# A change to a kernel

A Trainium2 kernel in Tile. Each change is traced through the code before it is run; then its result is given, and at the end why.

## The reference

~~~python
import numpy as np
import jax
import jax.numpy as jnp
def _softmax(x, axis=-1):
    return jax.nn.softmax(x, axis=axis)
def _gelu(x):
    return jax.nn.gelu(x, approximate=True)
def _silu(x):
    return jax.nn.silu(x)
def _sigmoid(x):
    return jax.nn.sigmoid(x)
def _layernorm(x, axis=-1, eps=1e-05):
    m = jnp.mean(x, axis=axis, keepdims=True)
    v = jnp.var(x, axis=axis, keepdims=True)
    return (x - m) / jnp.sqrt(v + eps)
def _scatter_add(tgt, idx, src, axis=0):
    return tgt.at[idx].add(src)
def _segment_sum(src, seg, n):
    return jax.ops.segment_sum(src, seg, n)
kernel_name = 'mk_gnn_preln_d1_gnn_r8_5a7bb6'
def setup_inputs(seed: int=0):
    np.random.seed(seed)
    _w = jnp.asarray
    def _rec_inputs():
        import jax
        import jax.numpy as jnp
        _gk = jax.random.key(seed)
        x = 0.0001712 + 1 * jax.random.normal(jax.random.fold_in(_gk, 1), (12500, 16), jnp.float32)
        src = jax.random.randint(jax.random.fold_in(_gk, 2), (400000,), 0, 12500, jnp.int32)
        dst = jax.random.randint(jax.random.fold_in(_gk, 3), (400000,), 0, 12500, jnp.int32)
        _o = jnp.argsort(dst, stable=True)
        src = src[_o]
        dst = dst[_o]
        edge_attr_8 = 0.000714719 + 1.00021 * jax.random.normal(jax.random.fold_in(_gk, 11), (400000, 8), jnp.float32)
        return (x, src, dst, edge_attr_8)
    x, src, dst, edge_attr_8 = _rec_inputs()
    def _L0_gnn_setup():
        import jax, jax.numpy as jnp
        import numpy as np
        N_NODES = 6250
        N_EDGES = 50000
        D = 16
        E_FEAT = 8
        N_LAYERS = 3
        BN_EPS = 1e-05
        def _nnconv(x, src, dst, edge_attr, ew, eb, rw, rb):
            W = (edge_attr @ ew + eb).reshape(edge_attr.shape[0], x.shape[1], rw.shape[1])
            xj = x[src]
            msg = jnp.einsum('ei,eio->eo', xj, W)
            agg = jax.ops.segment_sum(msg, dst, num_segments=x.shape[0])
            return agg + x @ rw + rb
        def _batchnorm(x, gamma, beta):
            mean = jnp.mean(x, axis=0)
            var = jnp.mean(jnp.square(x - mean), axis=0)
            return (x - mean) * jax.lax.rsqrt(var + BN_EPS) * gamma + beta
        key = jax.random.key(seed)
        ks = jax.random.split(key, 12)
        x = jax.random.normal(ks[0], (N_NODES, D), dtype=jnp.float32)
        edge_index = jax.random.randint(ks[1], (2, N_EDGES), 0, N_NODES, dtype=jnp.int64)
        edge_attr = jax.random.normal(ks[2], (N_EDGES, E_FEAT), dtype=jnp.float32)
        s = 0.1
        edge_w = jax.random.normal(ks[3], (N_LAYERS, E_FEAT, D * D), dtype=jnp.float32) * s
        edge_b = jax.random.normal(ks[4], (N_LAYERS, D * D), dtype=jnp.float32) * s
        root_w = jax.random.normal(ks[5], (N_LAYERS, D, D), dtype=jnp.float32) * s
        root_b = jax.random.normal(ks[6], (N_LAYERS, D), dtype=jnp.float32) * s
        bn_gamma = jnp.ones((N_LAYERS - 1, D), dtype=jnp.float32)
        bn_beta = jnp.zeros((N_LAYERS - 1, D), dtype=jnp.float32)
        pred_w = jax.random.normal(ks[7], (D, D), dtype=jnp.float32) * s
        pred_b = jax.random.normal(ks[8], (D,), dtype=jnp.float32) * s
        return {'x': x, 'edge_index': edge_index, 'edge_attr': edge_attr, 'edge_w': edge_w, 'edge_b': edge_b, 'root_w': root_w, 'root_b': root_b, 'bn_gamma': bn_gamma, 'bn_beta': bn_beta, 'pred_w': pred_w, 'pred_b': pred_b}
    _L0_gnn_all = _L0_gnn_setup()
    _L0_gnn_in = {k: v for k, v in _L0_gnn_all.items() if k in ('edge_w', 'edge_b', 'root_w', 'root_b', 'bn_gamma', 'bn_beta', 'pred_w', 'pred_b')}
    del _L0_gnn_all
    return {'x': x, 'src': src, 'dst': dst, 'edge_attr_8': edge_attr_8, 'L0_gnn_edge_w': _L0_gnn_in['edge_w'], 'L0_gnn_edge_b': _L0_gnn_in['edge_b'], 'L0_gnn_root_w': _L0_gnn_in['root_w'], 'L0_gnn_root_b': _L0_gnn_in['root_b'], 'L0_gnn_bn_gamma': _L0_gnn_in['bn_gamma'], 'L0_gnn_bn_beta': _L0_gnn_in['bn_beta'], 'L0_gnn_pred_w': _L0_gnn_in['pred_w'], 'L0_gnn_pred_b': _L0_gnn_in['pred_b']}
def reference(x, src, dst, edge_attr_8, L0_gnn_edge_w, L0_gnn_edge_b, L0_gnn_root_w, L0_gnn_root_b, L0_gnn_bn_gamma, L0_gnn_bn_beta, L0_gnn_pred_w, L0_gnn_pred_b):
    import jax
    import jax.numpy as jnp
    def _L0_gnn_ref(x, edge_index, edge_attr, edge_w, edge_b, root_w, root_b, bn_gamma, bn_beta, pred_w, pred_b):
        import jax, jax.numpy as jnp
        import numpy as np
        N_NODES = 6250
        N_EDGES = 50000
        D = 16
        E_FEAT = 8
        N_LAYERS = 3
        BN_EPS = 1e-05
        def _nnconv(x, src, dst, edge_attr, ew, eb, rw, rb):
            W = (edge_attr @ ew + eb).reshape(edge_attr.shape[0], x.shape[1], rw.shape[1])
            xj = x[src]
            msg = jnp.einsum('ei,eio->eo', xj, W)
            agg = jax.ops.segment_sum(msg, dst, num_segments=x.shape[0])
            return agg + x @ rw + rb
        def _batchnorm(x, gamma, beta):
            mean = jnp.mean(x, axis=0)
            var = jnp.mean(jnp.square(x - mean), axis=0)
            return (x - mean) * jax.lax.rsqrt(var + BN_EPS) * gamma + beta
        src, dst = (edge_index[0], edge_index[1])
        h = x
        for i in range(N_LAYERS - 1):
            h = _nnconv(h, src, dst, edge_attr, edge_w[i], edge_b[i], root_w[i], root_b[i])
            h = _batchnorm(h, bn_gamma[i], bn_beta[i])
            h = jax.nn.relu(h)
        h = _nnconv(h, src, dst, edge_attr, edge_w[-1], edge_b[-1], root_w[-1], root_b[-1])
        h = jax.nn.relu(h)
        return h @ pred_w + pred_b
    edge_index = jnp.stack([src, dst])
    h = jnp.maximum(_layernorm(x, axis=-1), 0.0)
    x = x + _L0_gnn_ref(h, edge_index, edge_attr_8, L0_gnn_edge_w, L0_gnn_edge_b, L0_gnn_root_w, L0_gnn_root_b, L0_gnn_bn_gamma, L0_gnn_bn_beta, L0_gnn_pred_w, L0_gnn_pred_b)
    return x
_drawn_inputs = setup_inputs
def setup_inputs(seed=0):
    import zlib
    import numpy as np
    out = dict(_drawn_inputs(seed))
    spreads = {'L0_gnn_bn_gamma': (1.0, 0.2), 'L0_gnn_bn_beta': (0.0, 0.1)}
    factors = {'L0_gnn_root_b': 7.314}
    for name, (base, spread) in spreads.items():
        noise = np.random.default_rng([zlib.crc32(name.encode()), seed]).standard_normal(out[name].shape)
        drawn = base * np.exp(spread * noise) if base else spread * noise
        out[name] = jnp.asarray(drawn.astype(out[name].dtype))
    for name, factor in factors.items():
        out[name] = (out[name] * factor).astype(out[name].dtype)
    return out
~~~

## The kernel

This version passes the check below. Parts that the changes do not touch are left out, as marked.

~~~python
from contextlib import ExitStack
import concourse.bass as bass
import concourse.tile as tile
from concourse import mybir
from concourse.bass import ds
from concourse.masks import make_identity
from concourse._compat import with_exitstack
FP = mybir.dt.float32
BF = mybir.dt.bfloat16
F16 = mybir.dt.float16
FR = mybir.dt.float32r
F8 = mybir.dt.float8e4
# ... lines 13 to 15 left out
AX = mybir.AxisListType
DVE = mybir.EngineType.DVE
PSUM = bass.MemoryType.PSUM
DRAM = bass.MemoryType.DRAM
P = 128
TU = 14
W = 64
BP = 125
CB = 4
RB = 25
Q = 4
QC = 4
ROOT = 32
QB = 3
NBKT = 33
BP2 = 17
NT = NBKT + 1
NH = 17
BH, BL = 4, 9
REC = 28
PG_STEP = 7
FINE = (0, 2)
SPREAD = 24
# ... lines 39 to 45 stand in the diff
@with_exitstack
def kernel_body(
    ctx: ExitStack,
    tc: tile.TileContext,
    x: bass.AP,
# ... lines 51 to 62 left out
):
    nc = tc.nc
    N, D = x.shape
    E, F = edge_attr.shape
    L = edge_w.shape[0]
    FD = F * D
    NC = N // BP
    NB = NC // CB
    EPS = 1e-5
    PQ = P // Q
    CQ = NC // Q
    STEPS = [(c, min(QC, CQ - c)) for c in range(0, CQ, QC)]
    UE = P * TU
    NBU = 2 * GROUPS
# ... lines 77 to 79 left out
    NU = NBU + NPU + (1 if TAIL else 0)
    assert N == BP * CB * NB and FD == P and NC == QB * NBKT + 1
    assert E == E0 + NPU * UE + TAIL * P and 4 * BH * W <= 1024
    const = ctx.enter_context(tc.tile_pool(name="const", bufs=1))
    dram = ctx.enter_context(tc.tile_pool(name="dram", bufs=1, space=DRAM))
    ident = const.tile([P, P], FP, name="ident")
    make_identity(nc, ident)
    def iota(name, shape, pattern, dtype, base=0, mult=0):
# ... lines 88 to 102 left out
    hx = const.tile([ROOT + D, N + W], FP, name="hx")
    hT = hx[:D]
    nodes = hx[:, :N].rearrange("d (p c) -> d p c", c=NC)
    h3 = const.tile([BP, NC, 3, D], BF, name="h3")
# ... lines 107 to 111 left out
    miscs = const.tile([P, GROUPS], I32, name="miscs")
    ctrl = const.tile([P, 2 * NU + 4], I32, name="ctrl")
    base_of, more_of, turns_of = 0, NU, 2 * NU
    ew = const.tile([FD, L, D], FP, name="ew")
    eb = const.tile([D, L, D], FP, name="eb")
    whole_w = const.tile([ROOT + D, L, PQ], FP, name="whole_w")
    gamma = const.tile([P, L - 1], FP, name="gamma")
    beta = const.tile([P, L - 1], FP, name="beta")
    alike = const.tile([P, Q, PQ], FP, name="alike")
    pw = const.tile([P, Q, D], FP, name="pw")
    pb = const.tile([P, D], FP, name="pb")
    tables = [dram.tile([N, D], FP, name=f"table{i}") for i in range(L)]
    halves = [(0, NH, NH), (NH, NT, NT - NH - 1)]
    sel_d = [[dram.tile([BP, QB, n, P], F8, name=f"sel{g}_{k}")
              for k, (_, _, n) in enumerate(halves)] for g in range(GROUPS)]
    seg_d = [dram.tile([P, NT, W], BF, name=f"seg{g}") for g in range(GROUPS)]
    attr_d = [dram.tile([P, NT, F], FP, name=f"attr{g}") for g in range(GROUPS)]
    spread = [g >= GROUPS - SPREAD for g in range(GROUPS)]
    SLOTS = W * NT
    spread_d = [[dram.tile([SLOTS + 1, ROW], FP, name=f"spread{g}_{s}") for s in range(2)]
                if spread[g] else None for g in range(GROUPS)]
    zeros_d = dram.tile([SLOTS, ROW], FP, name="zeros")
    v_d = [dram.tile([NBKT, P], F16, name=f"v{g}") for g in range(GROUPS)]
    x_rows = x.rearrange("(p c) d -> p c d", c=NC)
    out_rows = out.rearrange("(p c) d -> p c d", c=NC)
# ... lines 137 to 147 left out
    def to_root(pool, ps, layer, b):
        rows = pool.tile([BP, CB, D], FP, name="root_rows", bufs=2)
        nc.sync.dma_start(rows, tables[layer].rearrange("(p c) d -> p c d", c=NC)[
            :, b * CB:(b + 1) * CB, :])
        pr = ps.tile([ROOT + D, CB, BP], FP, name="pr", tag="pt", bufs=2)
        for j in range(CB):
            nc.tensor.matmul(pr[ROOT:, j, :], rows[:, j, :], ident[:BP, :BP], start=True,
# ... lines 155 to 157 left out
    def split(rows, rest, c0, c1):
        r = rows[:, c0:c1, :]
        rest = rest[:, c0:c1, :]
        nc.scalar.copy(h3[:, c0:c1, 0, :], r)
        nc.vector.tensor_sub(rest, r, h3[:, c0:c1, 0, :])
        nc.scalar.copy(h3[:, c0:c1, 1, :], rest)
        nc.vector.tensor_sub(h3[:, c0:c1, 2, :], rest, h3[:, c0:c1, 1, :])
    def row_blocks():
        return [slice(c, c + RB) for c in range(0, NC, RB)]
    def write_table(rows, layer, cs):
        nc.sync.dma_start(tables[layer].rearrange("(p c) d -> p c d", c=NC)[:, cs, :],
                          rows[:, cs, :])
# ... lines 170 to 173 left out
    nc.gpsimd.memset(beta, 0.0)
    nc.gpsimd.memset(pw, 0.0)
    nc.scalar.copy(whole_w[:D, :, :D], ident[:D, :D].unsqueeze(1).to_broadcast([D, L, D]))
    with tc.tile_pool(name="first", bufs=1) as first, \
            tc.tile_pool(name="psf", bufs=2, space=PSUM) as psf:
        dsts = first.tile([P, NU, TU], I32, name="dsts")
        whole = NBU + NPU
        cut = whole // 2
        nc.sync.dma_start(dsts[:, :cut, :], dst_u[:, :cut, :])
        nc.scalar.dma_start(dsts[:, cut:whole, :], dst_u[:, cut:, :])
        if TAIL:
            nc.sync.dma_start(dsts[:, whole, :TAIL], dst_tail)
        xt = first.tile([BP, NC, D], FP, name="xt")
# ... lines 187 to 191 left out
        with nc.allow_non_contiguous_dma(reason="small weights"):
# ... lines 193 to 196 left out
            for j in range(Q):
                at = slice(j * PQ, j * PQ + D)
                nc.scalar.dma_start(gamma[at], bn_gamma.rearrange("l o -> o l"))
                nc.scalar.dma_start(beta[at], bn_beta.rearrange("l o -> o l"))
                nc.scalar.dma_start(pw[at, j], pred_w)
            nc.scalar.dma_start(pb, pred_b.rearrange("(a o) -> a o", a=1).broadcast_to([P, D]))
        zeros = first.tile([W, NT * ROW], FP, name="zeros_s")
# ... lines 204 to 206 left out
        nc.vector.memset(alike, 0.0)
        for j in range(Q):
            nc.vector.tensor_add(alike, alike, ident[:, j * PQ:(j + 1) * PQ].unsqueeze(
                1).to_broadcast([P, Q, PQ]))
        nc.gpsimd.affine_select(out=above, in_=ones, pattern=[[1, P]], base=0,
                                channel_multiplier=-1, compare_op=ALU.is_gt, fill=0.0)
        nc.vector.scalar_tensor_tensor(tri, ident, -4096.0, above, ALU.mult, ALU.add)
        to = first.tile([P, NU, TU], FP, name="to")
        nc.vector.tensor_copy(to[:, :whole, :], dsts[:, :whole, :])
# ... lines 216 to 248 left out
        stat = first.tile([BP, NC], FP, name="stat")
        rstd = first.tile([BP, NC], FP, name="rstd")
        sq = first.tile([BP, NC, D], FP, name="sq")
# ... lines 252 to 269 left out
    class Sort:
# ... lines 271 to 275 left out
        def start(self):
            pool, us, g = self.pool, self.us, self.g
            ext, bkt, _, _ = self.nums
# ... lines 279 to 317 left out
        def ranks(self, s):
# ... lines 319 to 334 left out
            pm = self.ps.tile([P, 2, TU + 1], FP, name="pm", tag="pt", bufs=2)
# ... lines 336 to 341 left out
        def places(self):
            pool, us, rank = self.pool, self.us, self.rank
            _, _, row, col = self.nums
            flat = [P, 2, TU]
            over, pm = self.over, self.pm
            bad = badu[:, 2 * self.g:2 * self.g + 2]
            nc.vector.tensor_scalar(bad, pm[:, :, TU], float(W), BAD, ALU.is_gt, ALU.mult)
            if self.spread:
# ... lines 350 to 354 left out
                far = pool.tile(flat, FP, name="far", bufs=2)
# ... lines 356 to 368 left out
            far = pool.tile(flat, FP, name="far", bufs=2)
# ... lines 370 to 391 left out
        def scatter(self):
            def one(s, t):
# ... lines 394 to 398 left out
        def pick(self, half):
            pool = self.pool
            flat = slice(half, 2 * TU, 2)
# ... lines 402 to 408 left out
            rec = self.rec[:, flat].rearrange("p t (b c) -> p t b c", c=2)
            for b in range(BL):
                nc.vector.tensor_tensor(
                    pd[:, :, b], self.dig[:, flat, b].unsqueeze(2).to_broadcast(shape), rec,
                    ALU.mult)
            self.ops = getattr(self, "ops", []) + [(oh, pd)]
        def move(self, half):
            pool = self.pool
            if half == 0:
                self.moved = self.ps.tile([P, 2, 512], FP, name="moved")
# ... lines 419 to 436 left out
        def keep(self):
# ... lines 438 to 454 left out
            nc.vector.scalar_tensor_tensor(v, blk, float(P), lo, ALU.mult, ALU.add)
            nc.vector.tensor_sub(v, v, firsts[:, :NT])
            nc.vector.scalar_tensor_tensor(miscs[:, g:g + 1], lo[:, NBKT:], float(NC),
                                           blk[:, NBKT:], ALU.mult, ALU.add)
            pv = self.ps.tile([NBKT, P], FP, name="pv", tag="pt", bufs=2)
# ... lines 460 to 465 left out
            for t0, t1, _ in halves:
# ... lines 467 to 472 left out
        def selectors(self, k):
            pool, g = self.pool, self.g
            t0, _, n = halves[k]
            vb = pool.tile([BP, n, P], F16, name="vb", tag="vb", bufs=1)
            nc.sync.dma_start(
                vb.rearrange("p t s -> p (t s)"),
                v_d[g][t0:t0 + n, :].rearrange("t s -> (t s)").rearrange(
                    "(a n) -> a n", a=1).broadcast_to([BP, n * P]))
            for q in range(QB):
                sel = pool.tile([BP, n, P], BF, name="sel_k", tag="sel_k", bufs=2)
                nc.vector.tensor_scalar(sel, vb, lanes[:BP, q:q + 1], None, ALU.is_equal)
                sel8 = pool.tile([BP, n, P], F8, name="sel8", tag="sel8", bufs=2)
                nc.scalar.activation(sel8, sel, AF.Copy, saturate=False)
                nc.sync.dma_start(sel_d[g][k][:, q], sel8)
    def numbers(pool, g0, g1):
        n = (g1 - g0) * 2
        shape = [P, n, TU]
# ... lines 490 to 502 left out
        floor_over(lo, s, tmp, NC)
        nc.vector.scalar_tensor_tensor(blk, lo, -float(NC), s, ALU.mult, ALU.add)
        floor_over(bkt, blk, tmp, QB)
        floor_over(s, bkt, tmp, BL)
        nc.vector.scalar_tensor_tensor(col, s, -float(BL), bkt, ALU.mult, ALU.add)
        nc.vector.tensor_scalar(row, s, float(W), 4096.0, ALU.mult, ALU.add)
        units = slice(2 * g0, 2 * g1)
        nc.vector.scalar_tensor_tensor(
            bkt, wide[:, units].unsqueeze(2).to_broadcast(shape), BAD, bkt, ALU.mult, ALU.add)
# ... lines 512 to 515 left out
    def outer(z, attr, feats):
        T = z.shape[1]
        nc.vector.tensor_mul(
            z[:, :, :F, :],
            attr.unsqueeze(3).to_broadcast([P, T, F, D]),
            feats.unsqueeze(2).to_broadcast([P, T, F, D]),
        )
    class Layer:
        def __init__(self, layer, pool, ps, first):
            self.layer, self.pool, self.ps, self.first = layer, pool, ps, first
            self.later = []
        def new(self):
            return self.ps.tile([P, 2, FD + D], FP, name="sums", bufs=1 if self.first else 3)
        def pt(self, shape, name):
            return self.ps.tile(shape, FP, name=name, tag="pt", bufs=2)
        def add(self, sums, at_of, n, parts=1):
            layer, pool = self.layer, self.pool
            s = pool.tile([P, FD + D], FP, name="s", bufs=2)
            st = pool.tile([P, 2, P], FP, name="st", bufs=2)
            nc.scalar.copy(s[:n], sums[:n, 0])
            if parts == 2:
                nc.vector.tensor_add(s[:n], s[:n], sums[:n, 1])
            def turn():
                pt = self.pt([P, 2, P], "pst")
                nc.tensor.transpose(pt[:, 0, :n], s[:n, :FD], ident[:n, :n])
                nc.tensor.transpose(pt[:D, 1, :n], s[:n, FD:], ident[:n, :n])
                nc.scalar.copy(st[:, 0, :n], pt[:, 0, :n])
                nc.scalar.copy(st[:D, 1, :n], pt[:D, 1, :n])
            def put():
                po = self.pt([D, P], "po")
                nc.tensor.matmul(po[:, :n], ew[:, layer, :], st[:, 0, :n], start=True, stop=False)
                nc.tensor.matmul(po[:, :n], eb[:, layer, :], st[:D, 1, :n], start=False,
                                 stop=True)
                for k, at in enumerate(at_of()):
                    window = hT[:, ds(at, W)]
                    nc.vector.tensor_add(window, window, po[:, k * W:(k + 1) * W])
            return [turn, put]
        def bases(self, u, n):
            _, values = nc.values_load_multi_w_load_instructions(
                ctrl[0:1, base_of + u:base_of + u + n], engines=[DVE], min_val=0, max_val=N - 1,
                skip_runtime_bounds_check_because=IN_RANGE)
            return values
        def gather(self, z, idx):
            nc.gpsimd.indirect_dma_start(
                out=z, out_offset=None, in_=tables[self.layer],
                in_offset=bass.IndirectOffsetOnAxis(ap=idx, axis=0))
    class Selected:
        def __init__(self, lay, g, j, mates):
            self.lay, self.g, self.j, self.mates = lay, g, j, mates
# ... lines 565 to 569 left out
            self.fine = not lay.first and j in FINE
        def load(self):
            lay, g, pool = self.lay, self.g, self.lay.pool
            if self.j == 0:
                self.mates["attr"] = pool.tile([P, NT, F], FP, name="attr", bufs=2)
                nc.sync.dma_start(self.mates["attr"], attr_d[g])
            a, b = self.a - self.t0, self.b - self.t0
            n = min(self.b, NBKT) - self.a
            self.sel = pool.tile([BP, QB, n, P], F8, name="sel", tag="sel", bufs=2 if lay.first else 3)
# ... lines 579 to 587 stand in the diff
            self.px = lay.ps.tile([P, nt, 3, D], FP, name="px", bufs=2 if lay.first else 3)
            for t in range(nt):
                for q in range(QB):
                    nc.tensor.matmul(
                        self.px[:, t].rearrange("p s d -> p (s d)"),
# ... lines 593 to 595 left out
        def multiply(self):
            nt = self.px.shape[1]
            self.z = z = self.lay.pool.tile([P, nt, F + 1, D], FP, name="z", tag="z",
                                            bufs=3 if self.lay.first else 5)
            nc.vector.tensor_reduce(z[:, :, F, :], self.px.rearrange("p t s d -> p t d s"),
                                    AX.X, ALU.add)
            outer(z, self.mates["attr"][:, self.a:self.a + nt, :], z[:, :, F])
            if self.b == NT:
                far = self.mates["far"]
                outer(far, self.mates["attr"][:, NBKT:, :], far[:, :, F])
            if self.fine:
                self.z2 = self.lay.pool.tile([P, self.b - self.a, 2, FD + D], FR, name="z2",
                                             tag="z2", bufs=2)
                nc.scalar.copy(self.z2[:, :, 0, :], z.rearrange("p t f d -> p t (f d)"))
        def refine(self):
            self.seg = self.lay.masks[self.fine].pop(0)
            self.lay.masks[self.fine].append(self.seg)
            for s in range(2):
                rows = slice(s * W, (s + 1) * W)
                nc.scalar.copy(self.seg[rows, :self.b - self.a, s], self.segb[rows])
            if self.fine:
                nc.vector.tensor_sub(self.z2[:, :, 1, :],
                                     self.z.rearrange("p t f d -> p t (f d)"),
                                     self.z2[:, :, 0, :])
        def scatter(self):
            lay = self.lay
            if self.j == 0:
                self.mates["sums"] = lay.new()
            sums = self.mates["sums"]
            for t in range(self.a, self.b):
                if self.fine:
                    to, z = sums, self.z2[:, t - self.a]
                else:
                    to, z = sums[:, 0], self.z[:, t - self.a] if t < NBKT else (
                        self.mates["far"][:, 0])
                nc.tensor.matmul(to, self.seg[:, t - self.a].rearrange("p s w -> p (s w)"),
# ... lines 632 to 635 left out
            return lay.add(sums, lambda: lay.bases(2 * self.g, 2), P,
                           2 if FINE and not lay.first else 1)
    class Gathered:
        def __init__(self, lay, us, t0, mates):
            self.lay, self.us, self.t0, self.mates = lay, us, t0, mates
            self.sizes = [TU if u < NPU else TAIL for u in us]
            self.last = t0 + PG_STEP >= TU
# ... lines 643 to 648 stand in the diff
                self.mates["ea"] = []
                for u in self.us:
                    ea = pool.tile([P, TU * F], FP, name="ea", bufs=3 if self.lay.first else 6)
                    if u < NPU:
                        nc.sync.dma_start(ea, ea_u[:, NBU + u, :])
                    else:
                        nc.sync.dma_start(ea[:, :TAIL * F], ea_tail)
                    self.mates["ea"].append(ea.rearrange("p (t f) -> p t f", f=F))
            self.x, self.z = [], []
            for k, u in enumerate(self.us):
                T = min(self.t0 + PG_STEP, self.sizes[k]) - self.t0
# ... lines 660 to 666 stand in the diff
                self.x.append(xg)
        def select(self):
            pass
        def refine(self):
            pass
        def multiply(self):
            while self.gathers:
                self.gathers.pop(0)()
            self.seg = []
            for k, u in enumerate(self.us):
                xg = self.x[k]
                if xg is None:
                    self.z.append(None)
                    self.seg.append(None)
                    continue
                T = xg.shape[1]
                z = self.lay.pool.tile([P, T, F + 1, D], FP, name="zg", tag="zg",
                                       bufs=3 if self.lay.first else 4)
                self.z.append(z)
                outer(z, self.mates["ea"][k][:, self.t0:self.t0 + T, :], xg)
                nc.scalar.copy(z[:, :, F, :], xg)
                seg = self.lay.pool.tile([P, T, W], FP, name="seg", tag="segg", bufs=2 if self.lay.first else 4)
                c = u * TU + self.t0
                nc.vector.tensor_tensor(
                    seg, win.unsqueeze(1).to_broadcast([P, T, W]),
                    rel[:, c:c + T].unsqueeze(2).to_broadcast([P, T, W]), ALU.is_equal)
                self.seg.append(seg)
        def scatter(self):
            lay = self.lay
            if self.t0 == 0:
                self.mates["sums"] = lay.new()
            sums = self.mates["sums"]
# ... lines 699 to 707 left out
            if not self.last:
                return []
            n = len(self.us)
            return lay.add(sums, lambda: lay.bases(NBU + self.us[0], n), n * W)
    def further(lay, u0, count, which, T, e0, w0):
        pool = lay.pool
        width = P * T
        cut = slice(e0, e0 + count * width)
        s_v = src[cut].rearrange("(u p t) -> u p t", p=P, t=T)
        d_v = dst[cut].rearrange("(u p t) -> u p t", p=P, t=T)
        e_v = edge_attr[cut, :].rearrange("(u p t) f -> u p (t f)", p=P, t=T)
        turns = nc.values_load(ctrl[0:1, turns_of + which:turns_of + which + 1], min_val=0,
                               max_val=count, skip_runtime_bounds_check_because=IN_RANGE)
        with tc.For_i(0, turns) as g:
            more = nc.values_load(ctrl[0:1, ds(g + (more_of + u0), 1)], min_val=0,
                                  max_val=(N - 1) // W + 1,
                                  skip_runtime_bounds_check_because=IN_RANGE)
            base = nc.values_load(ctrl[0:1, ds(g + (base_of + u0), 1)], engines=[DVE],
                                  min_val=0, max_val=N - 1,
                                  skip_runtime_bounds_check_because=IN_RANGE)
            idx = pool.tile([P, T], I32, name="idx", tag="idx")
            nc.sync.dma_start(idx, s_v[ds(g, 1)].rearrange("u p t -> (u p) t"))
            far_i = pool.tile([P, T], I32, name="far_i", tag="far_i")
            nc.sync.dma_start(far_i, d_v[ds(g, 1)].rearrange("u p t -> (u p) t"))
            ea = pool.tile([P, T * F], FP, name="ea_f", tag="ea_f")
            nc.sync.dma_start(ea, e_v[ds(g, 1)].rearrange("u p t -> (u p) t"))
            ea = ea.rearrange("p (t f) -> p t f", f=F)
            far = pool.tile([P, T], FP, name="far", tag="far")
            nc.vector.tensor_copy(far, far_i)
            first_of = pool.tile([P, 1], FP, name="first_of", tag="first_of")
            nc.vector.tensor_scalar_add(first_of, base1[:, ds(g + u0, 1)], float(w0 * W) + 1.0)
            nc.vector.tensor_sub(far, far, first_of.to_broadcast([P, T]))
            z = pool.tile([P, T, F + 1, D], FP, name="z_f", tag="z_f")
            for j in range(T):
                lay.gather(z[:, j, F, :], idx[:, j:j + 1])
            outer(z, ea, z[:, :, F])
            with tc.For_i(0, more) as w:
                seg = pool.tile([P, T, W], FP, name="seg_f", tag="seg_f")
                nc.vector.tensor_tensor(
                    seg, win.unsqueeze(1).to_broadcast([P, T, W]),
                    far.unsqueeze(2).to_broadcast([P, T, W]), ALU.is_equal)
                sums = lay.new()
                for j in range(T):
                    nc.tensor.matmul(sums[:W, 0], seg[:, j, :],
                                     z[:, j].rearrange("p f d -> p (f d)"),
                                     start=(j == 0), stop=(j == T - 1))
                at = base + w * W + w0 * W
                for step in lay.add(sums, lambda: [at.with_bounds(min_val=0, max_val=N - 1)], W):
                    step()
                nc.vector.tensor_scalar_add(far, far, -float(W))
    def turns(pool):
# ... lines 759 to 764 left out
        nc.vector.tensor_reduce(t[:, 0:1], badu, AX.X, ALU.max)
        nc.vector.tensor_reduce(t[:, 1:2], wide[:, NBU:NBU + NPU], AX.X, ALU.max)
        nc.vector.tensor_copy(t[:, 2:3], wide[:, NU - 1:])
        nc.vector.tensor_reduce(t[:, 3:], t[:, :3], AX.X, ALU.max)
        nc.vector.tensor_single_scalar(t, t, 0.0, ALU.is_gt)
        nc.vector.tensor_scalar_mul(t[:, 0:1], t[:, 0:1], float(NBU))
# ... lines 771 to 780 stand in the diff
                                             name=f"mask{fine}{i}", bufs=1)
                                   for i in range(2)]
                for t in lay.masks[fine]:
                    for s in range(2):
                        nc.gpsimd.memset(t[(1 - s) * W:(2 - s) * W, :, s].bitcast(FP), 0.0)
            ways = [list(range(GROUPS - SPREAD)), list(range(GROUPS - SPREAD, GROUPS))]
            order = []
            for i in range(GROUPS):
                order.append(ways[(i + 1) * SPREAD // GROUPS > i * SPREAD // GROUPS].pop(0))
            items, fetches, starts = [], [], []
            steps = []
            for us in pairs:
                mates = {}
                steps += [(us, t0, mates) for t0 in range(0, TU, PG_STEP)]
            for i, g in enumerate(order):
                mates = {}
# ... lines 797 to 804 stand in the diff
                            fetches.append(items[-1])
            later = []
            gathers, scatters = [], []
            rates = [1.1 * (NU - NBU) * TU / len(items), 1.1 * SPREAD * 2 * TU / len(items)]
            due = [0.0, 0.0]
            def some_dmas():
                for k in range(2):
                    due[k] = min(due[k] + rates[k], 2 * rates[k])
                while max(due) >= 1:
                    for k, lists in enumerate((gathers, scatters)):
                        if due[k] < 1:
                            continue
                        due[k] -= 1
                        lists[:] = [q for q in lists if q]
                        if lists:
# ... lines 820 to 834 stand in the diff
                        items[i + 2].multiply()
                    if 0 <= i + 1 < n:
                        items[i + 1].refine()
                    todo = [q.pop(0) for q in later]
                    later[:] = [q for q in later if q]
                    if 0 <= i < n:
                        more = items[i].scatter()
                        if more:
                            later.append(more)
                        if isinstance(items[i], Gathered) and fetched < len(fetches):
                            fetches[fetched].fetch()
                            gathers.append(fetches[fetched].gathers)
                            fetched += 1
                    for step in todo:
                        step()
                    some_dmas()
                    if layer == 0 and 8 <= i < 8 + NB:
                        to_root(pool, ps, layer, i - 8)
                    if layer and 8 <= i < 8 + len(roots):
                        roots[i - 8]()
# ... lines 855 to 863 stand in the diff
                            return
                        g = order[i]
                        if way is not None and spread[g] != way:
                            return
                        if what == "start":
                            if spread[g] not in nums or g >= nums[spread[g]][0] + CHUNK:
                                nums[spread[g]] = numbers(
                                    sort, g, min(g + CHUNK, GROUPS if spread[g] else
                                                 GROUPS - SPREAD))
                            sorts[g] = Sort(sort, ps, g, nums[spread[g]])
                        if what == "keep":
                            while sorts[g].scatters:
                                sorts[g].scatters.pop(0)()
                        getattr(sorts[g], what)(*args)
                        if what == "scatter":
                            scatters.append(sorts[g].scatters)
# ... lines 880 to 887 left out
                    def quarter(k):
                        for what, lead, *args in plan:
                            if (k + lead) % 4 == 0:
                                stage(what, (k + lead) // 4, *args)
                    for k in range(-31, 0):
                        quarter(k)
                        some_dmas()
                    at = {k + j: 4 * i + j for i, k in enumerate(starts) for j in range(4)}
# ... lines 896 to 902 stand in the diff
            lay = Layer(layer, pool, ps, False)
            some = nc.values_load(ctrl[0:1, turns_of + 3:turns_of + 4], min_val=0, max_val=1,
                                  skip_runtime_bounds_check_because=IN_RANGE)
            with tc.For_i(0, some):
                further(lay, 0, NBU, 0, TU, 0, 0)
# ... lines 908 to 910 left out
    def whole(ps, layer):
        parts = []
        for c0, n in STEPS:
            act = ps.tile([P, 512], FP, name=f"act{c0}")
            for j in range(Q):
                at = j * CQ + c0
                nc.tensor.matmul(act[j * PQ:(j + 1) * PQ, :n * BP], whole_w[:, layer, :],
                                 nodes[:, :, at:at + n].rearrange("k p c -> k c p"),
                                 start=True, stop=True, skip_group_check=True)
            parts.append(act)
# ... lines 921 to 963 stand in the diff
                    :, :, :, :D]
                r, e = (quarters(a)[:, c0:c0 + n] for a in (rows, rest))
# ... lines 966 to 974 stand in the diff
    def roots_of(feats):
        def step(j, c0, c1):
            nc.scalar.copy(
                nodes[ROOT:, :, j * CQ + c0:j * CQ + c1].rearrange("d p c -> d c p"),
                feats[j * PQ:j * PQ + D, c0:c1])
        return [lambda j=j, c0=c0: step(j, c0, min(c0 + 2 * QC, CQ))
                for c0 in range(0, CQ, 2 * QC) for j in range(Q)]
    def predict():
        with tc.tile_pool(name="last", bufs=1) as last, \
                tc.tile_pool(name="psl", bufs=1, space=PSUM) as ps:
            rows = last.tile([BP, NC, D], FP, name="rows")
            nc.sync.dma_start(rows, x_rows)
            nc.vector.tensor_add(rows, rows, pb[:BP, :].unsqueeze(1).to_broadcast([BP, NC, D]))
            feats = last.tile([P, CQ, BP], FP, name="feats")
            acts = whole(ps, L - 1)
            for k, (c0, n) in enumerate(STEPS):
                f = feats[:, c0:c0 + n, :]
                nc.scalar.activation(f.rearrange("p c n -> p (c n)"), acts[k][:, :n * BP],
                                     AF.Relu)
                for c in range(n):
                    nc.tensor.matmul(acts[k][:BP, c * Q * D:(c + 1) * Q * D], f[:, c, :],
                                     pw.rearrange("p j d -> p (j d)"), start=True, stop=True,
                                     skip_group_check=True)
# ... lines 998 to 1012 stand in the diff
def kernel(**inputs):
    import numpy as np
    import concourse.bacc as bacc
    from concourse.bass_utils import run_bass_kernel_spmd
    nc = bacc.Bacc("TRN2", target_bir_lowering=False, num_devices=1)
    arrays, args = {}, []
    for name in _INS:
        a = np.ascontiguousarray(inputs[name])
        arrays[f"in_{name}"] = a
        args.append(nc.dram_tensor(f"in_{name}", a.shape, mybir.dt.from_np(a.dtype),
                                   kind="ExternalInput").ap())
    shape = arrays["in_x"].shape
    args.append(nc.dram_tensor("out_x", shape, FP, kind="ExternalOutput").ap())
# ... lines 1026 to 1029 left out
~~~

## The check

Each version is built for the chip and then run in the instruction-level simulator with its race detector on. The run must end, and the outputs must be finite and agree with the reference within bounds. A version can fail by a data race, a semaphore race, a deadlock, NaN or inf, wrong values, a read of memory that it has not written, or a refusal by the build. The simulator fills memory that was never written with NaN and refuses most reads of bytes that still belong to an earlier tile. Tile gives a tile its slot at its first write; tiles of one tag take their slots in the order in which the code first writes them, while other ready work may be reordered; a deadlock over slots is found when the kernel is built.

## Change 1, to the kernel above

~~~diff
--- before.py
+++ after.py
@@ -39,7 +39,8 @@
 ROW = 16
 GROUPS = 80
 CHUNK = 2
-AHEAD = 3
+AHEAD = (3, 6)
+LAG = 6
 BAD = 1.0e6
 MAGIC = 12582912.0
 IN_RANGE = "worked out from dst, whose entries are node numbers"
@@ -579,9 +580,11 @@
             nc.sync.dma_start(self.sel, sel_d[g][self.k][:, :, a:a + n, :])
             self.segb = pool.tile([P, b - a, W], BF, name="segb", tag="segb", bufs=4)
             nc.sync.dma_start(self.segb, seg_d[g][:, self.a:self.b, :])
+        def far(self):
             if self.j == 0:
-                self.mates["far"] = pool.tile([P, 1, F + 1, D], FP, name="z_far", bufs=3)
-                lay.gather(self.mates["far"][:, 0, F, :], miscs[:, g:g + 1])
+                far = self.lay.pool.tile([P, 1, F + 1, D], FP, name="z_far", bufs=3)
+                self.lay.gather(far[:, 0, F, :], miscs[:, self.g:self.g + 1])
+                self.mates["far"] = far
         def select(self):
             lay = self.lay
             nt = min(self.b, NBKT) - self.a
@@ -643,6 +646,8 @@
             self.gathers = []
         def load(self):
             pass
+        def far(self):
+            pass
         def fetch(self):
             pool = self.lay.pool
             if self.t0 == 0:
@@ -660,7 +665,7 @@
                 if T <= 0:
                     self.x.append(None)
                     continue
-                xg = pool.tile([P, T, D], FP, name="xg", tag="xg", bufs=2 * AHEAD + 2)
+                xg = pool.tile([P, T, D], FP, name="xg", tag="xg", bufs=2 * AHEAD[not self.lay.first] + 2)
                 self.gathers += [
                     lambda xg=xg, j=j, c=u * TU + self.t0 + j: self.lay.gather(
                         xg[:, j, :], srcs[:, c:c + 1]) for j in range(T)]
@@ -771,10 +776,9 @@
         nc.vector.tensor_scalar_mul(t[:, 1:2], t[:, 1:2], float(NPU))
         nc.vector.tensor_copy(ctrl[:, turns_of:], t)
     pairs = [list(range(NU - NBU))[i:i + 2] for i in range(0, NU - NBU, 2)]
-    def layer_sum(layer, roots=()):
-        with tc.tile_pool(name=f"l{layer}", bufs=2) as pool, \
-                tc.tile_pool(name=f"ps{layer}", bufs=1, space=PSUM) as ps:
-            lay = Layer(layer, pool, ps, layer == 0)
+    def layer_sum(layer):
+        with tc.tile_pool(name=f"l{layer}", bufs=2) as pool:
+            lay = Layer(layer, pool, None, layer == 0)
             lay.masks = {}
             for fine in [False] if layer == 0 else [False, True]:
                 lay.masks[fine] = [pool.tile([P, (NH + 1) // 2, 2, W], FR if fine else FP,
@@ -797,8 +801,9 @@
                 starts.append(len(items))
                 for j in range(4):
                     items.append(Selected(lay, g, j, mates))
-                    done = i * 4 + j + 1 if layer else (i + 1) * (j == 3) * 4
-                    while len(fetches) < done * len(steps) // (4 * GROUPS):
+                    done = i * 4 + j + 1 - LAG if layer else (i + 1) * (j == 3) * 4
+                    last = 4 * GROUPS - (LAG if layer else 0)
+                    while len(fetches) < done * len(steps) // last:
                         n = 1 if layer else 2
                         for step in steps[len(fetches):len(fetches) + n]:
                             items.append(Gathered(lay, *step))
@@ -820,15 +825,26 @@
                             lists[0].pop(0)()
                         if k == 1 and len(lists) > 1:
                             lists.append(lists.pop(0))
-            def flow(between):
-                for f in fetches[:AHEAD]:
-                    f.fetch()
-                    gathers.append(f.gathers)
-                fetched = AHEAD
+            ahead, started = AHEAD[layer > 0], 4 if layer else 0
+            for item in items[:started]:
+                item.load()
+            for f in fetches[:ahead]:
+                f.fetch()
+                gathers.append(f.gathers)
+            roots = []
+            if layer:
+                feats = pool.tile([P, CQ, BP], FP, name="feats", bufs=1)
+                normalise(layer - 1, feats, pool)
+                roots = roots_of(feats)
+            def flow(ps, between):
+                lay.ps = ps
+                fetched = ahead
                 n = len(items)
                 for i in range(-4, n + 3):
                     if 0 <= i + 4 < n:
-                        items[i + 4].load()
+                        if i + 4 >= started:
+                            items[i + 4].load()
+                        items[i + 4].far()
                     if 0 <= i + 3 < n:
                         items[i + 3].select()
                     if 0 <= i + 2 < n:
@@ -855,9 +871,11 @@
                     between(i)
                 assert not later
             if layer:
-                flow(lambda i: None)
+                with tc.tile_pool(name=f"ps{layer}", bufs=1, space=PSUM) as ps:
+                    flow(ps, lambda i: None)
             else:
-                with tc.tile_pool(name="sort", bufs=1) as sort:
+                with tc.tile_pool(name="sort", bufs=1) as sort, \
+                        tc.tile_pool(name=f"ps{layer}", bufs=1, space=PSUM) as ps:
                     sorts, nums = {}, {}
                     def stage(what, i, way=None, *args):
                         if not 0 <= i < GROUPS:
@@ -896,7 +914,7 @@
                     def between(i):
                         if i in at:
                             quarter(at[i])
-                    flow(between)
+                    flow(ps, between)
                     turns(sort)
         with tc.tile_pool(name=f"f{layer}", bufs=1) as pool, \
                 tc.tile_pool(name=f"psf{layer}", bufs=1, space=PSUM) as ps:
@@ -921,43 +939,54 @@
         return parts
     def quarters(a):
         return a.rearrange("p (j c) d -> p c j d", j=Q)
-    def normalise(layer, feats):
-        with tc.tile_pool(name=f"n{layer}", bufs=1) as npool, \
-                tc.tile_pool(name=f"psn{layer}", bufs=1, space=PSUM) as ps:
-            rows = npool.tile([BP, NC, D], FP, name="rows")
-            rest = npool.tile([BP, NC, D], FP, name="rest")
-            stat = npool.tile([P, 2, len(STEPS)], FP, name="stat")
+    def normalise(layer, feats, pool):
+        with tc.tile_pool(name=f"psn{layer}", bufs=1, space=PSUM) as ps:
+            rows = pool.tile([BP, NC, D], FP, name="rows", tag="z2", bufs=2)
+            rest = pool.tile([BP, NC, D], FP, name="rest", tag="z2", bufs=2)
+            n_steps = len(STEPS)
+            stat = pool.tile([P, 2, n_steps], FP, name="stat", bufs=1)
             acts = whole(ps, layer)
-            def total(k, by, name):
-                one = npool.tile([P, 1], FP, name=name + "_one")
-                nc.vector.tensor_reduce(one, stat[:, k], AX.X, ALU.add)
-                pm = ps.tile([P, 1], FP, name="pm")
-                nc.tensor.matmul(pm, alike.rearrange("p j d -> p (j d)"), one, start=True,
-                                 stop=True)
-                mean = npool.tile([P, 1], FP, name=name)
-                nc.vector.tensor_scalar_mul(mean, pm, by)
-                return mean
-            for k, (_, n) in enumerate(STEPS):
-                nc.vector.tensor_reduce(stat[:, 0, k:k + 1], acts[k][:, :n * BP], AX.X, ALU.add)
             for k in range(0, N, SLOTS):
                 m = min(SLOTS, N - k)
                 nc.sync.dma_start(hT[:, k:k + m], zeros_d.rearrange("s r -> (s r)").rearrange(
                     "(r s) -> r s", r=ROW)[:, :m])
-            less = total(0, -1.0 / N, "less")
+            def mean_of(parts, nodes_in, name):
+                n = parts.shape[1]
+                pm = ps.tile([P, 2], FP, name="pm")
+                nc.tensor.matmul(pm[:, :n], alike.rearrange("p j d -> p (j d)"), parts, start=True,
+                                 stop=True)
+                mean = pool.tile([P, n], FP, name=name, bufs=1)
+                nc.vector.tensor_scalar_mul(mean, pm[:, :n], 1.0 / nodes_in)
+                return mean
+            cut = STEPS[0][1] * BP
+            nc.vector.tensor_reduce(stat[:, 0, 0:1], acts[0][:, :cut], AX.X, ALU.add)
+            shift = mean_of(stat[:, 0, 0:1], -float(Q * cut), "shift")
             for k, (_, n) in enumerate(STEPS):
-                sq = npool.tile([P, QC * BP], FP, name="sq", bufs=2)
-                nc.scalar.activation(sq[:, :n * BP], acts[k][:, :n * BP], AF.Square, bias=less,
-                                     accum_out=stat[:, 1, k:k + 1])
-            scale = total(1, 1.0 / N, "scale")
-            nc.vector.tensor_scalar_add(scale, scale, EPS)
+                far = pool.tile([P, QC * BP], FP, name="far", tag="zg", bufs=4)[:, :n * BP]
+                nc.vector.tensor_scalar(far, acts[k][:, :n * BP], shift, 0.0, ALU.add, ALU.add,
+                                        accum_out=stat[:, 0, k:k + 1])
+                sq = pool.tile([P, QC * BP], FP, name="sq", tag="zg", bufs=4)[:, :n * BP]
+                nc.scalar.activation(sq, far, AF.Square, accum_out=stat[:, 1, k:k + 1])
+            both = pool.tile([P, 2], FP, name="both", bufs=1)
+            nc.vector.tensor_reduce(both, stat, AX.X, ALU.add)
+            mean = mean_of(both, N, "mean")
+            scale = pool.tile([P, 1], FP, name="scale", bufs=1)
+            nc.vector.tensor_mul(scale, mean[:, 0:1], mean[:, 0:1])
+            nc.vector.scalar_tensor_tensor(scale, mean[:, 1:2], EPS, scale, ALU.add, ALU.subtract)
             nc.scalar.activation(scale, scale, AF.Sqrt)
+            less = pool.tile([P, 1], FP, name="less", bufs=1)
+            nc.vector.tensor_sub(less, shift, mean[:, 0:1])
             nc.vector.reciprocal(scale, scale)
             nc.vector.tensor_mul(scale, scale, gamma[:, layer:layer + 1])
             for k, (c0, n) in enumerate(STEPS):
                 f = feats[:, c0:c0 + n, :]
                 flat = f.rearrange("p c n -> p (c n)")
                 nc.vector.tensor_scalar(flat, acts[k][:, :n * BP], less, scale, ALU.add, ALU.mult)
-                nc.scalar.activation(flat, flat, AF.Relu, bias=beta[:, layer:layer + 1])
+                if k % 2:
+                    nc.vector.tensor_scalar(flat, flat, beta[:, layer:layer + 1], 0.0, ALU.add,
+                                            ALU.max)
+                else:
+                    nc.scalar.activation(flat, flat, AF.Relu, bias=beta[:, layer:layer + 1])
                 for c in range(n):
                     nc.tensor.transpose(acts[k][:BP, c * P:(c + 1) * P], f[:, c, :], ident)
                 got = acts[k][:BP, :n * P].rearrange("p (c j d) -> p c j d", j=Q, d=PQ)[
@@ -966,9 +995,9 @@
                 parts = [quarters(h3[:, :, s, :])[:, c0:c0 + n] for s in range(3)]
                 nc.scalar.copy(parts[0], got)
                 nc.vector.tensor_copy(r, got)
-                quarter = tables[layer + 1].rearrange("(p j c) d -> p c j d", c=CQ, j=Q)
-                for c in range(n):
-                    nc.sync.dma_start(quarter[:, c0 + c], r[:, c])
+                to, frm = (a.rearrange("p (j c) d -> p j (c d)", j=Q)[:, :, c0 * D:(c0 + n) * D]
+                           for a in (tables[layer + 1].rearrange("(p c) d -> p c d", c=NC), rows))
+                nc.sync.dma_start(to, frm)
                 nc.vector.tensor_sub(e, r, parts[0])
                 nc.scalar.copy(parts[1], e)
                 nc.vector.tensor_sub(parts[2], e, parts[1])
@@ -998,15 +1027,11 @@
                 r = quarters(rows)[:, c0:c0 + n]
                 nc.vector.tensor_add(r, r, acts[k][:BP, :n * Q * D].rearrange(
                     "p (c j d) -> p c j d", j=Q, d=D))
-                quarter = out.rearrange("(p j c) d -> p c j d", c=CQ, j=Q)
-                for c in range(n):
-                    nc.sync.dma_start(quarter[:, c0 + c], r[:, c])
-    layer_sum(0)
-    for layer in range(1, L):
-        with tc.tile_pool(name=f"h{layer}", bufs=1) as hpool:
-            feats = hpool.tile([P, CQ, BP], FP, name="feats")
-            normalise(layer - 1, feats)
-            layer_sum(layer, roots_of(feats))
+                to, frm = (a.rearrange("p (j c) d -> p j (c d)", j=Q)[:, :, c0 * D:(c0 + n) * D]
+                           for a in (out_rows, rows))
+                nc.sync.dma_start(to, frm)
+    for layer in range(L):
+        layer_sum(layer)
     predict()
 _INS = ['x', 'src', 'dst', 'edge_attr_8', 'L0_gnn_edge_w', 'L0_gnn_edge_b', 'L0_gnn_root_w',
         'L0_gnn_root_b', 'L0_gnn_bn_gamma', 'L0_gnn_bn_beta', 'L0_gnn_pred_w', 'L0_gnn_pred_b']
~~~

### Trace

1. Hunks in order.
   - `AHEAD` becomes (3, 6) and `LAG = 6` is added.
   - The `z_far` gather moves from `load` to a new `far()`, with an empty one in `Gathered`.
   - Tag `xg` gets 8 slots in layer 0 and 14 later.
   - `layer_sum` opens PSUM later.
   - Item placement uses `LAG` and `last`.
   - Four loads and `ahead` fetches precede `normalise`, which now runs inside `layer_sum`, with `feats` in pool `l{layer}`.
   - `flow` takes `ps`.
   - `normalise` borrows tags `z2` and `zg`, takes shifted statistics, and splits the ReLU over two engines.
   - Table and output stores merge into one DMA per step.
   - The driver loop shrinks.

2. Sizes. NC=100, CQ=25, and STEPS has 7 entries, (0,4)…(20,4),(24,1). UE=1792, so E0=286720 if the 160 group units hold UE edges each. Then NPU=63 and TAIL=3, giving 64 pointed units, 32 pairs and 64 steps.

3. Item placement, layers above 0. `done = i*4 + j + 1 - LAG` starts at -5, and a negative floor never exceeds 0, so nothing is added. At done=5, 5*64//314=1, so the first Gathered item is at index 11. The middle spacing is about 4.9 items. At the end done=314, so 314*64//314=64 and every step is placed. In layer 0 `last=320`, as before. `items[:4]` are all Selected.

4. Names. Is `lay.ps` None when used? `load` and `fetch` touch only the pool, and `flow` sets `lay.ps = ps` before any `select` or `new`. `Sort(sort, ps, …)` closes over the `ps` of the layer-0 `with`, bound before `stage` runs. `roots` is bound before `flow`. `fetched` is local to `flow`, where it is incremented.

5. `far()`. At i=-4 `items[0].far()` runs outside the `started` test, so preloaded items get it too. It sets `mates["far"]` seven trips before item 3, with b == NT, multiplies at i=1. Its gather reads `tables[layer]`, whose stores were traced in `normalise` before `flow`; had it stayed in `load`, it would have preceded them. In layers above 0 the `fetch` gathers are lambdas, first run by `some_dmas` or `multiply` inside `flow`, so they also follow the stores.

6. Slots of `sel`: bufs=3 in later layers, but four loads come before `normalise`. The fourth waits for item 0's `select`, which needs `h3` from `normalise`. Does `normalise` need the fourth load? It reads `hx`, `whole_w`, `alike`, `gamma`, `beta`, `ident` and `zeros_d`, none of them from that DMA. The only link would be the sync queue stalling behind a slotless write. The check says that tiles of one tag take their slots in the order of their first writes, while other ready work may be reordered. Ready work goes ahead of it, so there is no cycle.

7. Slots of `ea` (6). Six fetches fill pairs 0..2. The scatter of step 0 fetches pair 3, which waits for pair 0's slot until step 1's `multiply`. That multiply needs its gathers and `zg`/`segg` slots, none of which depend on pair 3. Delay only.

8. Slots of `xg`: 12 tiles ahead. After step k scatters, steps k+1..k+6 hold 12, under 14. First writes follow list order, and `multiply` drains only the oldest list.

9. Borrowed tags. `rows` and `rest` take 6400 B each, against `z2` at 9*288*4=10368 B, both bufs=2, and the two tiles fill the two slots. The first real `z2` write, in item 0's `multiply`, waits until the `normalise` reads finish; those never need `z2` again. `far` and `sq` take 2000 B in `zg` (4032 B, bufs=4), two per step, each dying quickly. No cycle.

10. PSUM. `psn` holds seven `act` banks plus one `pm` bank, 8 in all. Its `with` closes before `ps{layer}` opens. `pm` is reused once, after `tensor_scalar_mul` has read it. Layer 0 still opens one PSUM pool for both users.

11. SBUF space. Layer 0 keeps its tiles. Later layers gain 6*448=2688 B of `xg` plus six small statistics tiles; `feats` (12500 B) was already live beside this pool. Constants in the missing lines keep the total from being formed, so some risk stays.

12. Statistics. `alike[p,q,d]` is 1 where p mod 32 = d, so the matmul adds the quarters. `shift` = sum over 4*500 nodes times -1/2000, minus the first block's mean. `stat[:, 0, 0:1]` is overwritten later, after the matmul's read, which Tile orders. Each step writes both stat entries for k=0..6, so all 14 exist before the reduction to `both`. An accumulator output is a read-out written to its destination, so `stat` needs no initial value. With op1 add and 0.0, the sum is of x+shift.

13. Variance: scale = m0², then (m1+EPS)-m0², with m0 small because of the shift, so cancellation is mild. `less = shift - mean0` is minus the true mean. The removed Square bias is replaced by the already shifted `far`. For odd k, add `beta` then max 0 equals ReLU. The scalars are [P,1] fp32 or immediates; one PSUM tensor input at most.

14. Zeroing `hT` follows `whole`'s matmul reads in program order and precedes window additions in `flow`; Tile tracks both. Root copies use partitions from ROOT on.

15. Merged DMA. The view "p (j c) d -> p j (c d)" is [125,4,400]; slice c0*16:(c0+n)*16 names node p*100+j*25+c on both sides, the same nodes as before. For c0=24, n=1, columns 384:400. The partition is dim 0 and the last run is contiguous. `r` is written before the store.

16. Other waits. Removing `hpool` and `npool` drops only pool-exit releases; the successor tiles take slots through the layer pool. The next layer's preloads touch `sel_d`, `seg_d` and `attr_d`, complete after layer 0, and the intervening `f{layer}` loops precede them.

17. Weighing. The riskiest new access is the fourth `sel` load ahead of `normalise`; `normalise` reads nothing from it, and by the check other ready work may be reordered. The early table read is closed by `items[i + 4].far()` inside `flow`. The residual doubt is the unseen SBUF total. The forecast is that the version passes.

Verdict before the run: it passes the check (chance of passing: 84 in 100).

### Result

The version passed the check.

## Why change 1 passed

A near version produced NaN or inf:

~~~text
NonfiniteError: attr0_343 has 34816 nan elements, 100%
~~~

From that version to this one:

~~~diff
--- before.py
+++ after.py
@@ -826,5 +826,5 @@
                         if k == 1 and len(lists) > 1:
                             lists.append(lists.pop(0))
-            ahead, started = AHEAD[layer > 0], 4
+            ahead, started = AHEAD[layer > 0], 4 if layer else 0
             for item in items[:started]:
                 item.load()
~~~

The easiest place to break is the new preload, `for item in items[:started]: item.load()`. It stands before `flow`, and in layer 0 also before any `Sort` stage is traced. A `Selected` item with `j == 0` reads `attr_d[g]`, and all of them read `sel_d` and `seg_d`. `selectors` visibly writes `sel_d` within the sort; the stores to the other two are left out, and likely stand there too.

`started = 4 if layer else 0` keeps layer 0 out. `items[:0]` is empty, and `if i + 4 >= started` holds from i=-4, so its loads stay in `flow`, after `for k in range(-31, 0)` has run the first sort quarters. Later layers may preload, since layer 0 filled these tensors.

The near version differs only in `started = 4`. Its message names `attr0_343`, likely `attr_d[0]`: `[P, NT, F]` is 128*34*8 = 34816 elements, the count reported, and `order[0]` is 0. All are NaN, so the whole tensor was read unwritten. The rule comes from the check: memory never written holds NaN. Tile tracks dependencies in traced order, so a load traced before its store has nothing to wait for. The near version on a chip: not run.

The trace in hindsight. The forecast was right. Steps 5, 6 and 9 carried most of it: the table read stays in `flow`, and no slot cycle forms. The risk the near version shows was not closed for layer 0: step 16 covered only "The next layer's preloads", and no step quoted `4 if layer else 0` as what keeps layer 0 safe. Step 5 is false in "seven trips before item 3": from i=-4 to i=1 is five trips. Step 3 is loose in "about 4.9 items": 314/64 = 4.9 counts only the `Selected` items per `Gathered` item, so in positions of `items` the spacing is about 5.9. The other numbers recount correctly. Step 11 rested on left-out lines; the pass settles that space doubt for the build, and also the slot-cycle doubt of step 6.

To carry over. When loads are hoisted ahead of a loop that several layers share, check for each layer, the first above all, that the stores to those DRAM tensors are traced before the hoisted point.
